# Cross-attention with layer norms and a quantised SiLU-gated feed-forward block

A Trainium2 kernel in raw Bass, and a series of changes to it. Each change is traced through the code, then its result is given.

The kernel attends from 8 batches of 56 queries over 1500 context rows in 12 tiles of 125 per batch, then projects, normalises and runs a quantised gated feed-forward block. Each engine has its own instruction stream, and named semaphores are the only ordering between streams. PE writes scores and projections into eight PSUM banks, grouped as `p_sw`, `p_m` and `p_n`, which are reused for many purposes. ACT and DVE empty these banks, while GpSimd computes low-order remainders and powers from SBUF. Every wait names a count, so its meaning depends on the order in which earlier instructions raise that semaphore.

## The inputs

The reference program's inputs, by name, type and shape:

~~~text
x: float32 [8, 56, 128]
ctx_768: float32 [8, 1500, 96]
L0_xattn_Wq: float32 [128, 512]
L0_xattn_Wk: float32 [96, 512]
L0_xattn_Wv: float32 [96, 512]
L0_xattn_Wout: float32 [512, 128]
L0_xattn_bout: float32 [128]
L0_ffn_clip_x: float32 [1]
L0_ffn_clip_down: float32 [1]
L0_ffn_w_gate: float32 [352, 128]
L0_ffn_w_up: float32 [352, 128]
L0_ffn_w_down: float32 [128, 352]
~~~

## The kernel

This version passes the check below. Parts that the changes do not touch are left out, as marked.

~~~python
import concourse.bass as bass
from concourse import mybir
from contextlib import ExitStack
F32 = mybir.dt.float32
F32R = mybir.dt.float32r
BF16 = mybir.dt.bfloat16
I8 = mybir.dt.int8
ACT = mybir.ActivationFunctionType
ALU = mybir.AluOpType
AX = mybir.AxisListType
B, S, D = 8, 56, 128
M, C = 1500, 96
H, DH = 8, 64
F = 352
KT = 125
T = M // KT
HQ = H * S
G = 4
GQ = HQ // G
MC = 500
NM = M // MC
CHUNKS = G * NM
PAIRS = B // 2
TOK = 2 * S
ALLTOK = B * S
LAG = 3
LO_POOL = tuple(range(0, T, 2))
LO_DVE = tuple(range(1, T, 2))
HALF_T = T // 2
THIRD_T = T // 3
FIRST_CHUNK_PLAN = (0, 0, 1, 0, 1, 2, 2, 2, 2, 2)
FULL_HEADS = 2
LOOP_QUERIES = ((4, 5), (6,), (7,))
HP = H // 2
RING = 4
SCALE = DH ** -0.5
EPS = 1e-5
QMAX = 127.0
CTX_ROWS = (slice(0, 112), slice(112, KT))
PACKED = [(g, j) for g in range(2) for j in range(3)]
HALVES = [slice(0, ALLTOK // 2), slice(ALLTOK // 2, ALLTOK)]
FT = [(0, 128), (128, 128), (256, 96)]
def chunks_at(b, t):
    if t >= T - 2:
        return [(b + 2, t - (T - 2))] if b + 2 < B else []
    if b + 1 >= B:
        return []
    if b == 0:
        return [(1, c) for c in range(sum(FIRST_CHUNK_PLAN[:t]), sum(FIRST_CHUNK_PLAN[:t + 1]))]
    if b == B - 2:
        return [(b + 1, c) for c in ((2, 3) if t == 0 else (t + 3,) if t + 3 < CHUNKS else ())]
    return [(b + 1, t + 2)]
def lo_before(n, tiles):
    return len(tiles) * (n // T) + sum(t < n % T for t in tiles)
def program(nc, x_d, ctxT_d, ctx_d, wqkT_d, wvT_d, wout_d, misc_d, wg_d, wu_d, wd_d, out_d):
    stack = ExitStack()
    with stack:
        def sb(name, shape, dt=F32):
            return stack.enter_context(nc.sbuf_tensor(name, shape, dt))
        def ps(name, cols=512, dt=F32):
            return stack.enter_context(nc.psum_tensor(name, [128, cols], dt))
        def sem(name):
            return stack.enter_context(nc.semaphore(name))
# ... lines 64 to 134 left out
        warm = sb("warm", [1, 2])
        filler = sb("filler", [128, 1], BF16)
        q_full = [buf[0:C, j, TOK:ALLTOK] for buf in (silu, hh) for j in range(3)]
        p_sw = ps("p_sw", 2 * 512)
        p_m = ps("p_m", NM * 512)
        p_n = ps("p_n", NM * 512)
        p_s = [p_sw[:, 512 * i:512 * i + 512] for i in range(2)]
        p_mb = [p_m[:, 512 * i:512 * i + 512] for i in range(NM)]
        p_nb = [p_n[:, 512 * i:512 * i + 512] for i in range(NM)]
        p_o, p_x = p_nb[0:2], p_nb[2]
        q_banks = [p_s[1], p_s[0], p_mb[0], p_mb[1], p_o[1], p_mb[2], p_mb[1], p_o[1]]
        qk_banks = [p_s, p_nb[0:2], p_s, p_s]
        first_q = [bank[0:C, 2 * TOK * k:2 * TOK * (k + 1)] for bank, k in ((p_x, 0), (p_x, 1), (p_s[0], 0), (p_s[1], 0))]
        g0_banks = [p_x, p_o[1]]
        g_banks = [None, p_x, p_s[1]]
        u0_banks = [p_mb[0], p_s[0]]
        u2_banks = [p_mb[2], p_o[0]]
        u_banks = p_mb
        xh_banks = [p_o[0], p_s[1]]
        y_banks = [p_o[0], p_o[1]]
        names = """
            x0_loaded x_loaded vo_loaded misc_loaded ffn_loaded filler_made warm_made ident_made consts_made ones_made minus_made minus_copied
            ln_step ln0_step pow_made xn_made xn3_made xnT_made xnT_copied wqk_made wqk_copied wvo_made wvo_copied clip_exp clip_step
            first_q_made first_q_hi_made first_q_full_made ctxT0_hi_made ctxT0_rest_made ctxT1_hi_made first_ctxT_lo_made first_ctx_hi_made
            first_q_lo_made first_max_made xn0_made shift_made xb_made q_made q_hi_made q_full_made q_lo_made last_q_lo_made row_made ctxT_hi_made ctxT_lo_made ctx_hi_made ctx_lo_made
# ... lines 160 to 173 left out
        block = stack.enter_context(nc.Block())
        def pair0(tile, heads):
            return tile[0:C, 0:2, heads.start * S:heads.stop * S].rearrange("p b (h i) -> p h b i", i=S)
        def by_batch(bank):
            return bank.rearrange("p (h b i) -> p h b i", b=2, i=S)
        def key_piece(k):
            return slice(k * MC, (k + 1) * MC)
        def wait_ctxT_hi(eng, b, k):
            if b == 0 and k == 0:
                eng.wait_ge(s.ctxT0_hi_made, 1)
            elif b == 0:
                eng.wait_ge(s.ctxT0_rest_made, k)
            elif b == 1:
                eng.wait_ge(s.ctxT1_hi_made, k + 1)
            else:
                eng.wait_ge(s.ctxT_hi_made, NM * (b - 2) + k + 1)
        def wait_ctxT_lo(eng, b):
            if b == 0:
                eng.wait_ge(s.first_ctxT_lo_made, NM)
            else:
                eng.wait_ge(s.ctxT_lo_made, NM * b)
        def wait_ctxT_in(eng, b):
            if b % 2:
                eng.wait_ge(ctxT_loaded[1], 16 * (b // 2 + 1))
            else:
                eng.wait_ge(ctxT_loaded[0], 16 * (b // 2))
        @block.sync
        def _(sp):
            def load_ctxT(b):
                sp.dma_start(ctxT_in[b % 2][:, :], ctxT_d[b, :, :]).then_inc(ctxT_loaded[b % 2], 16)
            def load_ctx(b):
                for rows in CTX_ROWS:
                    sp.dma_start(ctx_in[b % 2][rows, :, :].rearrange("k t c -> k (t c)"), ctx_d[b, rows, :])\
                        .then_inc(ctx_loaded[b % 2], 16)
            def move_max(b, g):
                sp.wait_ge(s.max_made, G * (b - 1) + g + 1)
                sp.dma_start(q_hi[C:C + 1, b, g * GQ:(g + 1) * GQ].bitcast(F32),
                             maxima[b % 2][:, g:g + 1]).then_inc(max_moved[b % 2], 16)
# ... lines 212 to 247 left out
            sp.wait_ge(s.y_step, 2)
            sp.dma_start(out_d[:, HALVES[0]], y[:, HALVES[0]]).then_inc(s.out_stored, 16)
            sp.wait_ge(s.out_stored, 32)
        @block.gpsimd
        def _(pool):
# ... lines 253 to 275 left out
            pool.wait_ge(s.pow_made, 4)
            pool.tensor_scalar(nt[:, three], nt[:, three], 3.0, None, ALU.subtract).then_inc(s.pow_made, 1)
            pool.wait_ge(s.pow_made, 5)
            pool.tensor_tensor(rstd[:, three], nt[:, three], rstd[:, three], ALU.mult).then_inc(s.pow_made, 1)
            pool.wait_ge(s.pow_made, 6)
            pool.tensor_tensor(nt[:, three], minus_mean[:, three], rstd[:, three], ALU.mult).then_inc(s.shift_made, 1)
            pool.wait_ge(s.shift_made, 1)
            pool.tensor_scalar(xn[:, 3, :], x_in[:, 3, :], mv[:, 3, 0:1], rstd[:, 3:4], ALU.subtract, ALU.mult).then_inc(s.xn3_made, 1)
            pool.wait_ge(s.ctxT0_hi_made, 1)
            pool.wait_ge(s.ctxT0_rest_made, 2)
            for k in range(NM):
                pool.tensor_tensor(ctxT_lo[0][:, key_piece(k)], ctxT_in[0][:, key_piece(k)], ctxT_hi[0][0:C, key_piece(k)],
                                   ALU.subtract).then_inc(s.first_ctxT_lo_made, 1)
            pool.wait_ge(s.first_q_full_made, G)
            def split_first_q_lo(b):
                pool.tensor_tensor(q_lo[:, b, :], e_full[0:C, b, :], q_hi[0:C, b, :], ALU.subtract)\
                    .then_inc(s.first_q_lo_made, 1)
                pool.wait_ge(s.first_q_lo_made, b + 1)
            split_first_q_lo(0)
            pool.wait_ge(ctx_loaded[0], 32)
            pool.tensor_copy(ctx_hi[0][:, :, 0:C], ctx_in[0][:, :, :]).then_inc(s.first_ctx_hi_made, 1)
            pool.wait_ge(s.first_ctx_hi_made, 1)
            def split_q_lo(h):
                pool.wait_ge(s.q_full_made, h + 1)
                pool.tensor_tensor(q_lo[:, 2:B, h * S:(h + 1) * S],
                                   q_full[h].rearrange("p (b i) -> p b i", i=S),
                                   q_hi[0:C, 2:B, h * S:(h + 1) * S], ALU.subtract).then_inc(s.q_lo_made, 1)
                pool.wait_ge(s.q_lo_made, h + 1)
            def split_ctxT_lo(b, k):
                wait_ctxT_hi(pool, b, k)
                if k == 0 and b >= 2:
                    pool.wait_ge(s.scored, T * (b - 1))
                pool.tensor_tensor(ctxT_lo[b % 2][:, key_piece(k)], ctxT_in[b % 2][:, key_piece(k)],
                                   ctxT_hi[b % 3][0:C, key_piece(k)], ALU.subtract).then_inc(s.ctxT_lo_made, 1)
                pool.wait_ge(s.ctxT_lo_made, NM * (b - 1) + k + 1)
            def split_ctx_lo(b, k):
                if b:
                    pool.wait_ge(s.ctx_hi_made, 2 * (b - 1) + (1 if k == 0 else 2))
                if k == 0 and b >= 2:
                    pool.wait_ge(s.pv_done, T * (b - 1))
                tiles = slice(k * THIRD_T, (k + 1) * THIRD_T)
                pool.tensor_tensor(ctx_lo[b % 2][:, tiles, :], ctx_in[b % 2][:, tiles, :], ctx_hi[b % 2][:, tiles, 0:C],
                                   ALU.subtract).then_inc(s.ctx_lo_made, 1)
                pool.wait_ge(s.ctx_lo_made, 3 * b + k + 1)
            for k in range(2):
                split_ctx_lo(0, k)
            for n in range(T * B):
# ... lines 323 to 354 left out
                if b in (3, 5) and t == 2:
                    p = (b - 3) // 2
                    pool.wait_ge(s.veps2_made, p + 1)
                    pool.tensor_tensor(rstd2[:, :], veps2[:, :], minus_half[:, 0:1], ALU.pow)\
                        .then_inc(s.pow2_made, 1)
# ... lines 360 to 375 left out
            pool.tensor_scalar(late_nt[:, :], late_rstd[:, :], late_rstd[:, :], late_veps[:, :], ALU.mult, ALU.mult)\
                .then_inc(s.late_pow, 1)
            pool.wait_ge(s.veps2_made, PAIRS - 1)
            pool.tensor_tensor(rstd2[:, :], veps2[:, :], minus_half[:, 0:1], ALU.pow).then_inc(s.pow2_made, 1)
            pool.wait_ge(s.silu_made, 3)
            pool.wait_ge(s.up2_made, 1)
# ... lines 382 to 384 left out
        def _(act):
# ... lines 386 to 388 left out
            def copy_wqk(j, banks):
                act.wait_ge(s.wqk_made, j + 1)
                act.activation(wqk[:, :, j, :], banks[:, 0:1024].rearrange("d (k c) -> d k c", k=2)[:, :, 0:C], ACT.Copy)\
                    .then_inc(s.wqk_copied, 1)
            def split_first_q(g):
                act.wait_ge(s.first_q_made, g + 1)
                heads = slice(2 * g, 2 * g + 2)
                act.activation(pair0(q_hi, heads), by_batch(first_q[g]), ACT.Copy).then_inc(s.first_q_hi_made, 1)
                act.activation(pair0(e_full, heads), by_batch(first_q[g]), ACT.Copy).then_inc(s.first_q_full_made, 1)
            copy_wqk(0, p_sw)
            act.wait_ge(s.xnT_made, 1)
            act.activation(xnT[:, 0:TOK], p_mb[2][:, 0:TOK], ACT.Copy, scale=-0.5).then_inc(s.xnT_copied, 1)
            split_first_q(0)
            copy_wqk(1, p_n)
            def normalised(p):
                act.activation(xn[:, p, :], x_in[:, p, :], ACT.Identity, bias=nt[:, p:p + 1], scale=rstd[:, p:p + 1])\
                    .then_inc(s.xn_made, 1)
            split_first_q(1)
            act.wait_ge(s.wqk_made, 3)
            act.activation(wqk[:, :, 2:HP, :].rearrange("d k j c -> d k (j c)"),
                           p_sw[:, 0:1024].rearrange("d (k c) -> d k c", k=2)[:, :, 0:2 * C], ACT.Copy).then_inc(s.wqk_copied, 1)
            act.wait_ge(s.shift_made, 1)
            for g in range(2, G):
                normalised(g - 1)
                split_first_q(g)
            act.wait_ge(s.xnT_made, 2)
            act.activation(xnT[:, TOK:ALLTOK], p_s[0][:, 0:ALLTOK - TOK], ACT.Copy, scale=-0.5).then_inc(s.xnT_copied, 1)
            def row_copy():
                act.wait_ge(s.row_made, 1)
                act.activation(q_hi[C:C + 1, 0, 2 * GQ:HQ], p_mb[2][C:C + 1, 2 * GQ:HQ], ACT.Copy).then_inc(max_moved[0], 32)
            def split_q(h):
                q_psum = q_banks[h][0:C, TOK:ALLTOK]
                act.wait_ge(s.q_made, h + 1)
                act.activation(q_hi[0:C, 2:B, h * S:(h + 1) * S], q_psum.rearrange("p (b i) -> p b i", i=S), ACT.Copy)\
                    .then_inc(s.q_hi_made, 1)
                if h < FULL_HEADS:
                    act.activation(q_full[h], q_psum, ACT.Copy).then_inc(s.q_full_made, 1)
            def ctxT1_hi(k):
                if k == 0:
                    wait_ctxT_in(act, 1)
                act.activation(ctxT_hi[1][0:C, key_piece(k)], ctxT_in[1][:, key_piece(k)], ACT.Copy)\
                    .then_inc(s.ctxT1_hi_made, 1)
# ... lines 431 to 436 left out
            def split_ctxT_hi(b, k):
                if k == 0:
                    wait_ctxT_in(act, b)
                    if b >= 3:
                        act.wait_ge(s.scored, T * (b - 2))
                act.activation(ctxT_hi[b % 3][0:C, key_piece(k)], ctxT_in[b % 2][:, key_piece(k)], ACT.Copy)\
                    .then_inc(s.ctxT_hi_made, 1)
            def split_ctx_hi(b, k):
                if k == 0:
                    act.wait_ge(ctx_loaded[b % 2], 32 * (b // 2 + 1))
                    if b >= 2:
                        act.wait_ge(s.pv_done, T * (b - 1))
                tiles = slice(k * HALF_T, (k + 1) * HALF_T)
                act.activation(ctx_hi[b % 2][:, tiles, 0:C], ctx_in[b % 2][:, tiles, :], ACT.Copy)\
                    .then_inc(s.ctx_hi_made, 1)
            for n in range(T * B):
# ... lines 453 to 457 left out
                if b == 2 and t in (1, 2, 5):
                    j = t // 2
                    act.activation(wvo[C:128, :, j, :], wvo[32 * j:32 * j + 32, :, 3, :], ACT.Copy).then_inc(s.wvo_copied, 1)
                if b == 1 and t == 2:
                    act.wait_ge(s.misc_loaded, 16)
# ... lines 463 to 471 left out
                else:
                    if b == 1 and t == 11:
                        act.wait_ge(s.wvo_made, 1)
                        for par, bank in enumerate((p_o[0], p_x)):
                            act.activation(wvo[0:C, :, par::2, :], bank[0:C, 0:HP * D].rearrange("p (g j c) -> p g j c", g=2, c=D),
                                           ACT.Copy).then_inc(s.wvo_copied, 1)
                    if n == LO_DVE[0]:
                        act.wait_ge(s.first_max_made, G)
# ... lines 480 to 496 left out
            for k in range(2):
                blocks = slice(k * (HQ // 64), (k + 1) * (HQ // 64))
                act.wait_ge(s.inverted, k + 1)
                act.activation(inv_t[32:64, blocks], inv_t[0:32, blocks], ACT.Copy).then_inc(s.inv_second, 1)
            act.wait_ge(s.late_projected, 1)
            act.activation(x1[:, PAIRS - 2, :], p_o[0][0:TOK, 0:D], ACT.Copy).then_inc(s.late_kept, 1)
            act.activation(warm[:, :], sig127[0:1, :], ACT.Silu)
            act.wait_ge(s.shift2_made, 1)
            act.activation(x1_now[:, :], p_x[0:TOK, 0:D], ACT.Identity, bias=shift2[:, :], scale=0.5)\
                .then_inc(s.last_centred, 1)
            for k, dst in enumerate((wgT[:, :], wuT[:, :], wdT[:, :, :])):
                src = p_mb[k].bitcast(BF16)
                if k == 2:
                    act.wait_ge(s.late_x_made, 1)
                    act.wait_ge(s.late_pow, 3)
                    act.activation(xh[:, PAIRS - 2, :], late_x[:, :], ACT.Copy, scale=late_rstd[:, :]).then_inc(s.late_xh_made, 1)
                act.wait_ge(s.wT_made, k + 1)
                if k < 2:
                    act.activation(dst, src[:, 0:F], ACT.Copy).then_inc(s.wT_copied, 1)
                else:
                    act.activation(dst[:, 0:2, :], src[:, 0:2 * D].rearrange("p (f n) -> p f n", n=D), ACT.Copy)
                    act.activation(dst[0:96, 2, :], src[0:96, 2 * D:3 * D], ACT.Copy).then_inc(s.wT_copied, 1)
            act.wait_ge(s.x1T_made, 1)
            act.activation(x1T[:, :], p_s[0][:, 0:ALLTOK], ACT.Copy).then_inc(s.x1T_copied, 1)
            act.wait_ge(s.xmax_step, 5)
            others = HALVES[1]
            act.activation(x8[:, others], xh_banks[1][:, others], ACT.Copy, scale=xs[:, 2:3]).then_inc(s.x8_made, 1)
            act.wait_ge(s.xscale_made, 1)
            for k, cols in enumerate(HALVES):
# ... lines 526 to 537 left out
            act.wait_ge(s.hs_made, 1)
            act.activation(h8[:, 1, :], hh[:, 1, 0:ALLTOK], ACT.Copy, scale=hs[:, 2:3]).then_inc(s.h8_made, 1)
            act.wait_ge(s.h8_made, 1)
            for cols in HALVES:
                act.activation(hq[:, 1, cols], h8[:, 1, cols], ACT.Copy).then_inc(s.h1_quantised, 1)
            act.wait_ge(s.y_step, 3)
            act.dma_start(out_d[:, HALVES[1]], y[:, HALVES[1]]).then_inc(s.out_stored, 16)
        @block.vector
        def _(dve):
# ... lines 547 to 554 left out
            dve.wait_ge(s.ln0_step, 2)
            dve.tensor_scalar(veps[:, 0:1], mv[:, 0, 1:2], EPS, None, ALU.add).then_inc(s.ln0_step, 1)
            dve.wait_ge(s.x_loaded, 16)
            for p in range(1, PAIRS):
# ... lines 559 to 575 left out
            dve.tensor_scalar(minus_mean[:, 1:PAIRS], mv[:, 1:PAIRS, 0], -1.0, None, ALU.mult)
            dve.tensor_scalar(veps[:, 1:PAIRS], mv[:, 1:PAIRS, 1], EPS, None, ALU.add).then_inc(s.ln_step, 1)
            dve.wait_ge(first_ctxT_loaded[0], 16)
            dve.tensor_copy(ctxT_hi[0][0:C, key_piece(0)], ctxT_in[0][:, key_piece(0)]).then_inc(s.ctxT0_hi_made, 1)
# ... lines 580 to 582 left out
            def first_max(g):
                dve.wait_ge(s.max_scored, NM * (g + 1))
                banks = (p_m, p_n)[g % 2][0:GQ, :].rearrange("p (k c) -> p k c", k=NM)
                dve.reduce_max(maxima[0][:, g:g + 1], banks[:, :, 0:MC], AX.XY).then_inc(s.first_max_made, 1)
            def split_q_lo(h):
                dve.wait_ge(s.q_hi_made, h + 1)
                heads_q = slice(h * S, (h + 1) * S)
                dve.tensor_tensor(q_lo[:, 2:B, heads_q],
                                  q_banks[h][0:C, TOK:ALLTOK].rearrange("p (b i) -> p b i", i=S),
                                  q_hi[0:C, 2:B, heads_q], ALU.subtract).then_inc(s.last_q_lo_made, 1)
            def chunk(b, c):
                dve.wait_ge(s.max_scored, CHUNKS * b + c + 1)
                dve.reduce_max(chunk_max[:, c // NM, c % NM:c % NM + 1], p_mb[c % NM][0:GQ, 0:MC], AX.X)\
                    .then_inc(s.chunk_max_made, 1)
            def group(b, g):
                dve.wait_ge(s.chunk_max_made, CHUNKS * (b - 1) + NM * g + NM)
                dve.reduce_max(maxima[b % 2][:, g:g + 1], chunk_max[:, g, :], AX.X).then_inc(s.max_made, 1)
            for g in range(G):
                first_max(g)
            def e_lo_from_psum(n):
                k = n % RING
                dve.wait_ge(s.exp_made, 2 * n + 2)
                dve.tensor_tensor(e_lo[:, k, :], p_x[0:KT, 0:HQ], e_hi[:, k, :], ALU.subtract).then_inc(s.lo_dve_made, 1)
            def normalise(b, par, step):
                done = 5 * b
                if step == 0:
                    dve.wait_ge(s.pv_done, T * b + T)
                    dve.transpose(den_t[:, :], p_o[par][C:128, 0:HQ]).then_inc(s.norm_step, 1)
                elif step == 1:
                    dve.wait_ge(s.norm_step, done + 1)
# ... lines 613 to 638 left out
                def columns(k, cols, blocks, heads):
                    dve.transpose(den_t[:, cols], p_o[1][C:128, cols]).then_inc(step[k], 1)
                def invert(k, cols, blocks, heads):
                    dve.wait_ge(step[k], 1)
                    dve.reciprocal(inv_t[0:32, blocks], den_t[:, cols].rearrange("p (k j) -> p k j", j=32)[:, :, 0])\
                        .then_inc(s.inverted, 1)
                def rows(k, cols, blocks, heads):
                    dve.wait_ge(s.inverted, k + 1)
                    dve.wait_ge(s.inv_second, k + 1)
                    dve.wait_ge(s.inv_third, k + 1)
                    dve.transpose(inv[:, cols], inv_t[:, blocks].unsqueeze(2).to_broadcast([C, n_blocks, 32]))\
                        .then_inc(step[k], 1)
                def scale(first, n_heads):
                    cols = slice(first * S, (first + n_heads) * S)
                    dve.tensor_tensor(attn[0:C, first // 4, first % 4:first % 4 + n_heads, 1, :],
                                      p_o[1][0:C, cols].rearrange("p (h i) -> p h i", i=S),
                                      inv[:, cols].rearrange("p (h i) -> p h i", i=S), ALU.mult)\
                        .then_inc(s.last_attn_made, 1)
# ... lines 657 to 669 left out
            def residual(p, step):
# ... lines 671 to 680 left out
                elif step == 2:
                    dve.wait_ge(s.ln2_step, 2 * p + 1)
                    dve.tensor_scalar(x1[:, p, :], x1_now[:, :], 1.0, None, ALU.mult).then_inc(s.x1_kept, 1)
                    dve.bn_aggr(mv2[:, :], stats2[:, :]).then_inc(s.ln2_step, 1)
                else:
                    dve.wait_ge(s.ln2_step, 2 * p + 2)
                    dve.tensor_scalar(veps2[:, :], mv2[:, 1:2], EPS, None, ALU.add).then_inc(s.veps2_made, 1)
            def layernorm2(p):
                dve.tensor_scalar(x1_now[:, :], x1_now[:, :], mv2[:, 0:1], None, ALU.subtract)\
                    .then_inc(s.x_centred, 1)
                dve.wait_ge(s.pow2_made, 4 * p + 4)
                dve.wait_ge(s.x_centred, p + 1)
                dve.tensor_scalar(xh[:, p, :], x1_now[:, :], rstd2[:, :], -0.5, ALU.mult, ALU.mult).then_inc(s.xh_made, 1)
# ... lines 694 to 696 left out
            def quantise_weights(step):
                if step == 0:
                    dve.wait_ge(s.ffn_loaded, 80)
                    for k, w in ((0, wg), (3, wu)):
                        dve.reduce_max(wmax[:, k:k + 2], w[:, 0:2, :], AX.X, apply_absolute_value=True)
                        dve.reduce_max(wmax[0:96, k + 2:k + 3], w[0:96, 2, :], AX.X, apply_absolute_value=True)
                    dve.reduce_max(wmax[:, 6:7], wd[:, :], AX.X, apply_absolute_value=True).then_inc(s.w_step, 1)
                elif step == 1:
                    dve.wait_ge(s.w_step, 2)
                    dve.tensor_scalar(wscale[:, :], wmax[:, :], 1.0 / QMAX, None, ALU.mult).then_inc(s.w_step, 1)
                    dve.wait_ge(s.w_step, 3)
                    dve.reciprocal(winv[:, :], wscale[:, :]).then_inc(s.w_step, 1)
                elif step < 4:
                    dve.wait_ge(s.w_step, 4)
                    for w, q, r, cols in (jobs[0:3], jobs[3:])[step - 2]:
                        dve.tensor_scalar(w8[0:w.shape[0], cols], w, r, None, ALU.mult).then_inc(s.w_step, 1)
                else:
                    for n in (range(4), range(4, 7))[step - 4]:
# ... lines 715 to 717 left out
            for b in range(B):
# ... lines 719 to 721 left out
                for t in range(T):
# ... lines 723 to 752 left out
                    if b == B - 1 and t == 6:
                        dve.reduce_max(xmax[:, 0:2], xh[:, 0:2, :], AX.X, apply_absolute_value=True).then_inc(s.xmax3_step, 1)
                    if b == B - 1 and t == 8:
                        dve.wait_ge(s.xmax3_step, 1)
                        dve.reduce_max(xmax[:, 3:4], xmax[:, 0:2], AX.X).then_inc(s.xmax3_step, 1)
                    if b == B - 1 and t == 9:
                        dve.wait_ge(s.xmax3_step, 2)
                        dve.tensor_scalar(xmax[:, 2:3], xmax[:, 3:4], -1.0, None, ALU.mult).then_inc(s.xmax_step, 1)
            e_lo_from_psum(T * B - 1)
            normalise_last()
            late = PAIRS - 2
            dve.wait_ge(s.late_kept, 1)
            dve.bn_stats(late_stats[:, :], x1[:, late, :]).then_inc(s.late_step, 1)
            dve.wait_ge(s.late_step, 1)
            dve.bn_aggr(late_mv[:, :], late_stats[:, :]).then_inc(s.late_step, 1)
            dve.wait_ge(s.late_step, 2)
            dve.tensor_scalar(late_veps[:, :], late_mv[:, 1:2], EPS, None, ALU.add).then_inc(s.late_veps_made, 1)
            dve.tensor_scalar(late_x[:, :], x1[:, late, :], late_mv[:, 0:1], -0.5, ALU.subtract, ALU.mult)\
                .then_inc(s.late_x_made, 1)
            dve.wait_ge(s.late_x_made, 1)
            dve.reduce_max(late_max[:, :], late_x[:, :], AX.X, apply_absolute_value=True).then_inc(s.late_step, 1)
            dve.wait_ge(s.projected, PAIRS - 1)
            dve.bn_stats(stats2[:, :], p_x[0:TOK, 0:D]).then_inc(s.ln2_step, 1)
            dve.wait_ge(s.ln2_step, 2 * PAIRS - 3)
            dve.bn_aggr(mv2[:, :], stats2[:, :]).then_inc(s.ln2_step, 1)
            dve.wait_ge(s.ln2_step, 2 * PAIRS - 2)
            dve.tensor_scalar(shift2[:, :], mv2[:, 0:1], -0.5, None, ALU.mult).then_inc(s.shift2_made, 1)
            dve.tensor_scalar(veps2[:, :], mv2[:, 1:2], EPS, None, ALU.add).then_inc(s.veps2_made, 1)
            dve.wait_ge(s.late_pow, 2)
            dve.scalar_tensor_tensor(late_rstd[:, :], late_nt[:, :], 3.0, late_rstd[:, :], ALU.subtract, ALU.mult)\
                .then_inc(s.late_pow, 1)
            dve.wait_ge(s.last_centred, 1)
            dve.reduce_max(xmax1[:, :], x1_now[:, :], AX.X, apply_absolute_value=True).then_inc(s.xmax_step, 1)
            dve.wait_ge(s.xmax_step, 1)
            dve.wait_ge(s.late_pow, 3)
            dve.wait_ge(s.late_step, 3)
            dve.scalar_tensor_tensor(xmax[:, 2:3], late_max[:, :], late_rstd[:, :], xmax[:, 2:3], ALU.mult, ALU.min)\
                .then_inc(s.late_step, 1)
            dve.wait_ge(s.pow2_made, 4 * (PAIRS - 2) + 1)
            newton_one(dve, rstd2[:, :], nt2[:, :], veps2[:, :], s.ln2_step, 2 * (PAIRS - 1))
            dve.wait_ge(s.xmax_step, 2)
            dve.wait_ge(s.late_step, 4)
            dve.scalar_tensor_tensor(xmax[:, 3:4], xmax1[:, :], rstd2[:, :], xmax[:, 2:3], ALU.mult, ALU.min)\
                .then_inc(s.xmax_step, 1)
            dve.tensor_scalar(xh[:, PAIRS - 1, :], x1_now[:, :], rstd2[:, :], -1.0, ALU.mult, ALU.mult)\
                .then_inc(s.xh_made, 1)
            dve.tensor_copy(x1[:, PAIRS - 1, :], p_x[0:TOK, 0:D]).then_inc(s.x1_kept, 1)
            dve.wait_ge(s.xmax_spread, 1)
            dve.reduce_max(xs[:, 1:2], p_mb[0][:, 0:TOK], AX.X).then_inc(s.xmax_step, 1)
            dve.wait_ge(s.xmax_step, 4)
            dve.reciprocal(xs[:, 2:3], xs[:, 1:2]).then_inc(s.xmax_step, 1)
            own, others = HALVES
            dve.wait_ge(s.xmax_step, 5)
            dve.wait_ge(s.xhT_made, 1)
            dve.tensor_scalar(x8[:, own], xh_banks[0][:, own], xs[:, 2:3], None, ALU.mult).then_inc(s.xmax_step, 1)
            dve.wait_ge(s.xmax_step, 6)
            dve.tensor_copy(xq[:, own], x8[:, own]).then_inc(s.x_quantised, 1)
            dve.tensor_scalar(xscale[:, :], wscale[:, 0:6], xs[:, 1:2], None, ALU.mult).then_inc(s.xscale_made, 1)
            dve.wait_ge(s.x8_made, 1)
            dve.tensor_copy(xq[:, others], x8[:, others]).then_inc(s.x_quantised, 1)
            def multiply(f, bank, cols, n_silu, n_up):
                fn = FT[f][1]
                dve.wait_ge(s.up_made, n_up)
                dve.wait_ge(s.silu_made, n_silu)
                dve.scalar_tensor_tensor(hh[0:fn, f, cols], bank[0:fn, cols], xscale[0:fn, 3 + f:4 + f],
                                         silu[0:fn, f, cols], ALU.mult, ALU.mult).then_inc(s.h_made, 1)
            for k, cols in enumerate(HALVES):
                multiply(0, u0_banks[k], cols, k + 1, k + 1)
            multiply(2, u2_banks[0], own, 3, 3)
            dve.wait_ge(s.h_made, 2)
            dve.reduce_max(h_flat[:, 3 * ALLTOK:3 * ALLTOK + 1], hh[:, 0, :], AX.X, apply_absolute_value=True).then_inc(s.h_step, 1)
            multiply(1, u_banks[1], slice(0, ALLTOK), 4, 4)
            dve.wait_ge(s.h_made, 4)
            dve.wait_ge(s.last_h_made, 1)
            dve.wait_ge(s.h_step, 1)
            dve.reduce_max(hmax1[:, :], h_flat[:, ALLTOK:3 * ALLTOK + 1], AX.X, apply_absolute_value=True)\
                .then_inc(s.hmax_ready, 1)
            dve.wait_ge(s.hmax_spread, 1)
            dve.reduce_max(hs[:, 1:2], p_o[0][:, 0:128], AX.X).then_inc(s.h_step, 1)
            dve.wait_ge(s.h_step, 2)
            dve.reciprocal(hs[:, 2:3], hs[:, 1:2]).then_inc(s.hs_made, 1)
            dve.wait_ge(s.hs_made, 1)
            for f in (0, 2):
                fn = FT[f][1]
                dve.tensor_scalar(h8[0:fn, f, :], hh[0:fn, f, 0:ALLTOK], hs[0:fn, 2:3], None, ALU.mult).then_inc(s.h_step, 1)
            dve.wait_ge(s.h_step, 4)
            for cols in HALVES:
                for f in (0, 2):
                    fn = FT[f][1]
                    dve.tensor_copy(hq[0:fn, f, cols], h8[0:fn, f, cols]).then_inc(s.h_quantised, 1)
            dve.tensor_tensor(hs[:, 0:1], hs[:, 1:2], wscale[:, 6:7], ALU.mult).then_inc(s.y_step, 1)
            dve.wait_ge(s.y_step, 1)
            for k, cols in enumerate(HALVES):
                dve.wait_ge(s.y_made, k + 1)
                dve.scalar_tensor_tensor(y[:, cols], y_banks[k][:, 0:ALLTOK // 2], hs[:, 0:1], x1T[:, cols],
                                         ALU.mult, ALU.add).then_inc(s.y_step, 1)
        @block.tensor
        def _(pe):
            def busy(n, bank, cols=512):
                for _ in range(n):
                    pe.matmul(bank[:, 0:cols], filler[:, :].to_broadcast([128, 128]),
                              filler[:, :].to_broadcast([128, cols]), start=True, stop=True)
            pe.wait_ge(s.filler_made, 1)
            busy(7, p_x)
            def weights_qk(j):
                if j < HP - 1:
                    pe.wait_ge(qk_loaded[j], 16)
                if j == 2:
                    pe.wait_ge(s.wqk_copied, 1)
                at = C if j == HP - 1 else 0
                for k in range(2):
                    rows = slice(k * DH, (k + 1) * DH)
                    last = pe.matmul(qk_banks[j][k][:, at:at + C], wqkT[rows, j, 0:D], wqkT[rows, j, D:D + C], start=True, stop=True)
                return last
# ... lines 867 to 871 left out
            busy(5, p_x, 128)
            def first_max_chunks(g):
                pe.wait_ge(s.first_q_hi_made, g + 1)
                if g >= 2:
                    pe.wait_ge(s.first_max_made, g - 1)
                for k in range(NM):
                    if g == 1 and k == 2:
                        pe.wait_ge(s.first_q_full_made, 2)
                    if g == 0:
                        wait_ctxT_hi(pe, 0, k)
                    pe.matmul((p_mb, p_nb)[g % 2][k][0:GQ, 0:MC], q_hi[0:C, 0, g * GQ:(g + 1) * GQ],
                              ctxT_hi[0][0:C, key_piece(k)], start=True, stop=True).then_inc(s.max_scored, 1)
# ... lines 884 to 909 left out
            def scores_hi(n):
                b, t = divmod(n, T)
                if t == 0:
                    pe.wait_ge(max_moved[b % 2], 16 * G * (b // 2 + 1))
                pe.matmul(p_s[n % 2][0:KT, 0:HQ], ctxT_hi[b % 3][:, t * KT:(t + 1) * KT], q_hi[:, b, :], start=False, stop=True)\
                    .then_inc(s.scored, 1)
# ... lines 916 to 940 left out
            def project(p):
                pe.wait_ge(s.attn_made, 2 * p + 2)
                if p == 0:
                    pe.wait_ge(s.wvo_copied, 5)
                for n, (g, j) in enumerate(PACKED):
                    last = pe.matmul(p_o[1][0:TOK, 0:D], attn[:, g, j, :, :].rearrange("c b i -> c (b i)"), wvo[:, g, j, :],
                                     start=(n == 0), stop=(n == 5))
                last.then_inc(s.projected, 1)
            def project_late(p):
                pe.wait_ge(s.attn_made, B - 1)
                pe.matmul(p_o[0][0:TOK, 0:D], ident[0:TOK, 0:TOK], xb[:, p, :], start=True, stop=False)
                for n, (g, j) in enumerate(PACKED):
                    last = pe.matmul(p_o[0][0:TOK, 0:D], attn_late[:, g, j, :, :].rearrange("c b i -> c (b i)"),
                                     wvo[:, g, j, :], start=False, stop=(n == 5))
                last.then_inc(s.late_projected, 1)
            def project_last(p):
                pe.wait_ge(s.lo_dve_made, len(LO_DVE) * B)
                pe.wait_ge(s.x1_made, PAIRS - 2)
                pe.matmul(p_x[0:TOK, 0:D], ident[0:TOK, 0:TOK], xb[:, p, :], start=True, stop=False)
                for h in range(H):
                    pe.wait_ge(s.last_attn_made, 1 + h // 2)
                    last = pe.matmul(p_x[0:TOK, 0:D], attn[0:C, h // 4, h % 4, :, :].rearrange("c b i -> c (b i)"),
                                     wvo[0:C, h // 4, h % 4, :], start=False, stop=(h == H - 1))
                last.then_inc(s.projected, 1)
            def weights_vo():
                pe.wait_ge(s.vo_loaded, 32)
                pe.wait_ge(s.attn_made, 1)
                pe.wait_ge(s.lo_dve_made, lo_before(T + 11, LO_DVE))
                for j in range(HP):
                    for k, bank in enumerate((p_o[0], p_x)):
                        rows = slice(k * DH, (k + 1) * DH)
                        last = pe.matmul(bank[0:C, j * D:(j + 1) * D], wvT[rows, j, :], wout[rows, j, :],
                                         start=True, stop=True)
                last.then_inc(s.wvo_made, 1)
            def transpose_weights(k):
                o = p_mb[k].bitcast(BF16)
                for f, (f0, fn) in enumerate(FT):
                    if k < 2:
                        last = pe.transpose(o[:, f0:f0 + fn], (wg_q, wu_q)[k][0:fn, f, :], ident16[0:fn, 0:fn])
                    else:
                        last = pe.transpose(o[0:fn, f * D:(f + 1) * D], wd_q[:, f0:f0 + fn], ident16[:, :])
                last.then_inc(s.wT_made, 1)
            def query(h):
                if h == 0:
                    pe.wait_ge(s.first_q_full_made, G)
                elif h == 1:
                    pe.wait_ge(s.xnT_copied, 2)
                elif h < 4:
                    pe.wait_ge(s.first_max_made, G - 1)
                elif h == 4:
                    pe.wait_ge(s.first_max_made, G)
                elif h >= 6:
                    pe.wait_ge(s.last_q_lo_made, h - 4)
                pe.matmul(q_banks[h][0:C, TOK:ALLTOK], wqk[:, h % 2, h // 2, :], xnT[:, TOK:ALLTOK], start=True, stop=True)\
                    .then_inc(s.q_made, 1)
            def row(g):
                return pe.matmul(p_mb[2][C:C + 1, g * GQ:(g + 1) * GQ], maxima[0][:, g:g + 1], ident[0:GQ, 0:GQ],
                                 start=True, stop=True)
            def first_queries(g):
                for k in range(2):
                    last = pe.matmul(first_q[g][:, k * TOK:(k + 1) * TOK], wqk[:, k, g, :], xnT[:, 0:TOK], start=True, stop=True)
                last.then_inc(s.first_q_made, 1)
            pe.wait_ge(s.wqk_copied, 1)
            pe.wait_ge(s.xnT_copied, 1)
            first_queries(0)
            weights_qk(1).then_inc(s.wqk_made, 1)
            busy(2, p_s[0], 128)
            first_max_chunks(0)
            pe.wait_ge(s.wqk_copied, 2)
            pe.wait_ge(s.first_q_full_made, 1)
            first_queries(1)
            weights_qk(2)
            weights_qk(3).then_inc(s.wqk_made, 1)
            first_max_chunks(1)
            pe.wait_ge(s.wqk_copied, 3)
            first_queries(2)
            first_queries(3)
            first_max_chunks(2)
            pe.wait_ge(s.first_q_full_made, 3)
            pe.wait_ge(s.xn_made, 2)
            pe.wait_ge(s.xn3_made, 1)
            for p in range(1, PAIRS):
                last = pe.transpose(p_s[0][:, (p - 1) * TOK:p * TOK], xn[:, p, :], ident[0:TOK, 0:TOK])
            last.then_inc(s.xnT_made, 1)
            first_max_chunks(3)
            pe.wait_ge(s.xnT_copied, 2)
            query(0)
            query(1)
            query(2)
            pe.wait_ge(s.first_max_made, G - 1)
            row(2)
            pe.wait_ge(s.first_max_made, G)
            row(3).then_inc(s.row_made, 1)
            query(3)
            pe.wait_ge(s.ones_made, 2)
            pe.wait_ge(s.minus_made, 1)
            scores_lo(0)
# ... lines 1038 to 1090 left out
            def gate(f):
                f0, fn = FT[f]
                pe.matmul(g_banks[f][0:fn, 0:ALLTOK], wgT[:, f0:f0 + fn], xq[:, :], start=True, stop=True)\
                    .then_inc(s.gate_made, 1)
# ... lines 1095 to 1100 left out
            for k in (1, 0):
                last = pe.matmul(u2_banks[k][0:96, HALVES[k]], wuT[:, 256:F], xq[:, HALVES[k]], start=True, stop=True)
            last.then_inc(s.up_made, 1)
            pe.wait_ge(s.silu_made, 1)
            gate(1)
            pe.matmul(u_banks[1][:, 0:ALLTOK], wuT[:, 128:256], xq[:, :], start=True, stop=True).then_inc(s.up_made, 1)
            pe.wait_ge(s.silu_made, 2)
            busy(11, p_o[1])
            pe.wait_ge(s.hmax_ready, 1)
            pe.matmul(p_o[0][:, 0:128], hmax1[:, 0:1].to_broadcast([128, 128]), ident_sig[1][:, :],
                      start=True, stop=True).then_inc(s.hmax_spread, 1)
            busy(7, p_o[1])
            for k, cols in enumerate(HALVES):
                pe.wait_ge(s.h_quantised, 2 * k + 1)
                pe.matmul(y_banks[k][:, 0:ALLTOK // 2], wdT[:, 0, :], hq[:, 0, cols], start=True, stop=False)
                pe.wait_ge(s.h1_quantised, k + 1)
                pe.matmul(y_banks[k][:, 0:ALLTOK // 2], wdT[:, 1, :], hq[:, 1, cols], start=False, stop=False)
                pe.wait_ge(s.h_quantised, 2 * k + 2)
                pe.matmul(y_banks[k][:, 0:ALLTOK // 2], wdT[0:96, 2, :], hq[0:96, 2, cols], start=False, stop=True)\
                    .then_inc(s.y_made, 1)
def newton_one(dve, r, t, v, step, n):
    dve.scalar_tensor_tensor(t, r, r, v, ALU.mult, ALU.mult).then_inc(step, 1)
    dve.wait_ge(step, n + 1)
    dve.scalar_tensor_tensor(r, t, 3.0, r, ALU.subtract, ALU.mult).then_inc(step, 1)
    dve.wait_ge(step, n + 2)
def kernel(x, ctx_768, L0_xattn_Wq, L0_xattn_Wk, L0_xattn_Wv, L0_xattn_Wout, L0_xattn_bout,
           L0_ffn_clip_x, L0_ffn_clip_down, L0_ffn_w_gate, L0_ffn_w_up, L0_ffn_w_down):
    import numpy as np
    from concourse import bacc
    from concourse.bass_utils import run_bass_kernel_spmd
# ... lines 1131 to 1148 left out
    args = [nc.dram_tensor(k, v.shape, mybir.dt.from_np(v.dtype), kind="ExternalInput").ap() for k, v in arrays.items()]
    out = nc.dram_tensor("out_d", (D, ALLTOK), F32, kind="ExternalOutput").ap()
# ... lines 1151 to 1155 left out
~~~

## The check

Each version is built for the chip and then run in the instruction-level simulator with its race detector on. The run must end, and the outputs must be finite and agree with the reference within bounds. A version can fail by a data race (a PSUM bank conflict among them), a semaphore race, a deadlock, NaN or inf, wrong values, a read of memory that it has not written, or a refusal by the build. The simulator fills memory that was never written with NaN and refuses most reads of bytes that still belong to an earlier tile.

## Change 1, to the kernel above

~~~diff
--- before.py
+++ after.py
@@ -1022,6 +1022,7 @@
             for p in range(1, PAIRS):
                 last = pe.transpose(p_s[0][:, (p - 1) * TOK:p * TOK], xn[:, p, :], ident[0:TOK, 0:TOK])
             last.then_inc(s.xnT_made, 1)
+            first_max_chunks(2)
             first_max_chunks(3)
             pe.wait_ge(s.xnT_copied, 2)
             query(0)
@@ -1110,12 +1111,13 @@
             pe.matmul(p_o[0][:, 0:128], hmax1[:, 0:1].to_broadcast([128, 128]), ident_sig[1][:, :],
                       start=True, stop=True).then_inc(s.hmax_spread, 1)
             busy(7, p_o[1])
+            pe.wait_ge(s.h_quantised, 1)
             for k, cols in enumerate(HALVES):
-                pe.wait_ge(s.h_quantised, 2 * k + 1)
                 pe.matmul(y_banks[k][:, 0:ALLTOK // 2], wdT[:, 0, :], hq[:, 0, cols], start=True, stop=False)
+            for k, cols in enumerate(HALVES):
                 pe.wait_ge(s.h1_quantised, k + 1)
                 pe.matmul(y_banks[k][:, 0:ALLTOK // 2], wdT[:, 1, :], hq[:, 1, cols], start=False, stop=False)
-                pe.wait_ge(s.h_quantised, 2 * k + 2)
+                pe.wait_ge(s.h_quantised, k + 2)
                 pe.matmul(y_banks[k][:, 0:ALLTOK // 2], wdT[0:96, 2, :], hq[0:96, 2, cols], start=False, stop=True)\
                     .then_inc(s.y_made, 1)
 def newton_one(dve, r, t, v, step, n):
~~~

The change issues `first_max_chunks(2)` once more after the `xn` transposes, and regroups the final matmuls so that both halves of `wdT[:, 0, :]` run behind one wait. Two things are to be checked: whether each `max_scored` count awaited by `first_max` and `chunk` still stands for the matmuls they read, and whether the new `h_quantised` thresholds cover every slice of `hq` read after them.

`first_max_chunks(2)` writes the three banks of `p_m` and adds 3 to `max_scored`. The calls for groups 0, 1 and 2 bring it to 9, where `first_max(2)` wakes and reduces `p_m` on DVE. The added call rewrites those banks. Its waits, `first_q_hi_made` at 3 and `first_max_made` at `g - 1` = 1, were already met by the earlier call, and the waits between the two calls are on ACT and GpSimd. Nothing holds PE until `first_max_made` is 3, so PE writes a bank that DVE may be reading, which the Trainium skill's page "PSUM — Partial Sum Buffer" calls a collision. The repeat also supplies counts 10 to 12, so `first_max(3)` wakes before group 3 is scored.

DVE raises `h_quantised` in the order half 0 `f` 0, half 0 `f` 2, half 1 `f` 0, half 1 `f` 2. The wait for 1 misses `hq[:, 0, cols]` of half 1, and `k + 2` = 3 misses `f` 2 of half 1. That second fault sits in the last matmuls; the `p_m` collision comes at the start.

Verdict: it fails with a data race.

Result: the version failed with a data race.

~~~text
PsumBankConflict: PSUM bank conflict (core 0): DVE READ(p_m) and the earlier PE WRITE(p_m) both use PSUM bank 2, partitions 0-31, and nothing orders them: the earlier instruction is PE instruction #47 and engine DVE is only synchronized with PE instructions through #43. Two engines may not access one 2048-byte PSUM bank within the same 32-partition quadrant at the same time, reads included and whether or not their bytes overlap (here partitions 0-111 on PE and 0-111 on DVE): the bank is one single-ported RAM per partition and the hardware does not arbitrate. On trn2 the NEFF runs to completion and NRT reports TRAINIUM_NC_ERROR_TYPE_PSUM_COLLISION (NRT_EXEC_COMPLETED_WITH_ERR, code 1004), a colliding read can return corrupted data and a colliding Activation or DVE write is mostly dropped; measured for every pairing of a PE write, an Activation read or write and a DVE read or write in one block, clean across quadrants and across banks. Order the two with a semaphore wait, or put them on different banks. (neuron-cc's scheduler fences such pairs, in a pass concourse does not run; Tile serializes the accesses to each PSUM bank.)
[cut]
~~~

## Change 2, to the kernel above

~~~diff
--- before.py
+++ after.py
@@ -144,7 +144,7 @@
         p_o, p_x = p_nb[0:2], p_nb[2]
         q_banks = [p_s[1], p_s[0], p_mb[0], p_mb[1], p_o[1], p_mb[2], p_mb[1], p_o[1]]
         qk_banks = [p_s, p_nb[0:2], p_s, p_s]
-        first_q = [bank[0:C, 2 * TOK * k:2 * TOK * (k + 1)] for bank, k in ((p_x, 0), (p_x, 1), (p_s[0], 0), (p_s[1], 0))]
+        first_q = [bank[0:C, 2 * TOK * k:2 * TOK * (k + 1)] for bank in (p_x, p_s[1]) for k in range(2)]
         g0_banks = [p_x, p_o[1]]
         g_banks = [None, p_x, p_s[1]]
         u0_banks = [p_mb[0], p_s[0]]
@@ -286,7 +286,7 @@
             for k in range(NM):
                 pool.tensor_tensor(ctxT_lo[0][:, key_piece(k)], ctxT_in[0][:, key_piece(k)], ctxT_hi[0][0:C, key_piece(k)],
                                    ALU.subtract).then_inc(s.first_ctxT_lo_made, 1)
-            pool.wait_ge(s.first_q_full_made, G)
+            pool.wait_ge(s.first_q_full_made, 3)
             def split_first_q_lo(b):
                 pool.tensor_tensor(q_lo[:, b, :], e_full[0:C, b, :], q_hi[0:C, b, :], ALU.subtract)\
                     .then_inc(s.first_q_lo_made, 1)
@@ -410,9 +410,11 @@
             act.wait_ge(s.shift_made, 1)
             for g in range(2, G):
                 normalised(g - 1)
-                split_first_q(g)
+                act.wait_ge(s.first_q_made, g + 1)
+                act.activation(pair0(q_hi, slice(2 * g, 2 * g + 2)), by_batch(first_q[g]), ACT.Copy).then_inc(s.first_q_hi_made, 1)
             act.wait_ge(s.xnT_made, 2)
             act.activation(xnT[:, TOK:ALLTOK], p_s[0][:, 0:ALLTOK - TOK], ACT.Copy, scale=-0.5).then_inc(s.xnT_copied, 1)
+            act.activation(pair0(e_full, slice(4, H)), by_batch(p_s[1][0:C, 0:HQ]), ACT.Copy).then_inc(s.first_q_full_made, 1)
             def row_copy():
                 act.wait_ge(s.row_made, 1)
                 act.activation(q_hi[C:C + 1, 0, 2 * GQ:HQ], p_mb[2][C:C + 1, 2 * GQ:HQ], ACT.Copy).then_inc(max_moved[0], 32)
@@ -982,7 +984,7 @@
                 last.then_inc(s.wT_made, 1)
             def query(h):
                 if h == 0:
-                    pe.wait_ge(s.first_q_full_made, G)
+                    pe.wait_ge(s.first_q_full_made, 3)
                 elif h == 1:
                     pe.wait_ge(s.xnT_copied, 2)
                 elif h < 4:
@@ -1016,7 +1018,6 @@
             first_queries(2)
             first_queries(3)
             first_max_chunks(2)
-            pe.wait_ge(s.first_q_full_made, 3)
             pe.wait_ge(s.xn_made, 2)
             pe.wait_ge(s.xn3_made, 1)
             for p in range(1, PAIRS):
~~~

The change puts the last two `first_q` groups into `p_s[1]`, merges their `e_full` copies into one after the `xnT` copy, and lowers the `first_q_full_made` waits to 3. Two things are to be checked: whether ACT's read of `first_q[2]` is ordered against `first_queries(3)` in the same bank, and whether `first_q_full_made` at 3 covers all of `e_full` and frees `p_s[1]` for `query(0)`.

The new list puts `first_q[2]` in columns 0 to 223 of `p_s[1]` and `first_q[3]` in columns 224 to 447, both on partitions 0 to 95. PE issues `first_queries(2)` and `first_queries(3)` with no wait between them, each raising `first_q_made` once. For `g` = 2, ACT runs `act.wait_ge(s.first_q_made, g + 1)`, a wait for 3, and then reads `first_q[2]`. A count of 3 says that group 2 is written; group 3's matmuls can still be writing. Disjoint columns give no protection, because a PE write and an ACT read may not share a bank and quadrant at the same time. No line orders the two.

`split_first_q(0)` and `split_first_q(1)` raise `first_q_full_made` to 2 and fill heads 0 to 3. The merged copy fills heads 4 to 7 and raises it to 3, so 3 covers all eight heads of `e_full`. It is also the last of these reads of `p_s[1]` in ACT's strict FIFO, so `query(0)` is safe. The unordered access is the one for group 2.

Verdict: it fails with a data race.

Result: the version failed with a data race.

~~~text
PsumBankConflict: PSUM bank conflict (core 0): Activation READ(p_sw) and the earlier PE WRITE(p_sw) both use PSUM bank 1, partitions 0-31, and nothing orders them: the earlier instruction is PE instruction #40 and engine Activation is only synchronized with PE instructions through #38. Two engines may not access one 2048-byte PSUM bank within the same 32-partition quadrant at the same time, reads included and whether or not their bytes overlap (here partitions 0-95 on PE and 0-95 on Activation): the bank is one single-ported RAM per partition and the hardware does not arbitrate. On trn2 the NEFF runs to completion and NRT reports TRAINIUM_NC_ERROR_TYPE_PSUM_COLLISION (NRT_EXEC_COMPLETED_WITH_ERR, code 1004), a colliding read can return corrupted data and a colliding Activation or DVE write is mostly dropped; measured for every pairing of a PE write, an Activation read or write and a DVE read or write in one block, clean across quadrants and across banks. Order the two with a semaphore wait, or put them on different banks. (neuron-cc's scheduler fences such pairs, in a pass concourse does not run; Tile serializes the accesses to each PSUM bank.)
[cut]
~~~

## Change 3, to the kernel above

~~~diff
--- before.py
+++ after.py
@@ -144,7 +144,7 @@
         p_o, p_x = p_nb[0:2], p_nb[2]
         q_banks = [p_s[1], p_s[0], p_mb[0], p_mb[1], p_o[1], p_mb[2], p_mb[1], p_o[1]]
         qk_banks = [p_s, p_nb[0:2], p_s, p_s]
-        first_q = [bank[0:C, 2 * TOK * k:2 * TOK * (k + 1)] for bank, k in ((p_x, 0), (p_x, 1), (p_s[0], 0), (p_s[1], 0))]
+        first_q = [bank[0:C, 2 * TOK * k:2 * TOK * (k + 1)] for bank in (p_x, p_s[1]) for k in range(2)]
         g0_banks = [p_x, p_o[1]]
         g_banks = [None, p_x, p_s[1]]
         u0_banks = [p_mb[0], p_s[0]]
@@ -286,7 +286,7 @@
             for k in range(NM):
                 pool.tensor_tensor(ctxT_lo[0][:, key_piece(k)], ctxT_in[0][:, key_piece(k)], ctxT_hi[0][0:C, key_piece(k)],
                                    ALU.subtract).then_inc(s.first_ctxT_lo_made, 1)
-            pool.wait_ge(s.first_q_full_made, G)
+            pool.wait_ge(s.first_q_full_made, 3)
             def split_first_q_lo(b):
                 pool.tensor_tensor(q_lo[:, b, :], e_full[0:C, b, :], q_hi[0:C, b, :], ALU.subtract)\
                     .then_inc(s.first_q_lo_made, 1)
@@ -408,11 +408,14 @@
             act.activation(wqk[:, :, 2:HP, :].rearrange("d k j c -> d k (j c)"),
                            p_sw[:, 0:1024].rearrange("d (k c) -> d k c", k=2)[:, :, 0:2 * C], ACT.Copy).then_inc(s.wqk_copied, 1)
             act.wait_ge(s.shift_made, 1)
+            normalised(1)
+            normalised(2)
+            act.wait_ge(s.first_q_made, G)
             for g in range(2, G):
-                normalised(g - 1)
-                split_first_q(g)
+                act.activation(pair0(q_hi, slice(2 * g, 2 * g + 2)), by_batch(first_q[g]), ACT.Copy).then_inc(s.first_q_hi_made, 1)
             act.wait_ge(s.xnT_made, 2)
             act.activation(xnT[:, TOK:ALLTOK], p_s[0][:, 0:ALLTOK - TOK], ACT.Copy, scale=-0.5).then_inc(s.xnT_copied, 1)
+            act.activation(pair0(e_full, slice(4, H)), by_batch(p_s[1][0:C, 0:HQ]), ACT.Copy).then_inc(s.first_q_full_made, 1)
             def row_copy():
                 act.wait_ge(s.row_made, 1)
                 act.activation(q_hi[C:C + 1, 0, 2 * GQ:HQ], p_mb[2][C:C + 1, 2 * GQ:HQ], ACT.Copy).then_inc(max_moved[0], 32)
@@ -776,8 +779,10 @@
             dve.wait_ge(s.ln2_step, 2 * PAIRS - 3)
             dve.bn_aggr(mv2[:, :], stats2[:, :]).then_inc(s.ln2_step, 1)
             dve.wait_ge(s.ln2_step, 2 * PAIRS - 2)
+            dve.tensor_scalar(veps2[:, :], mv2[:, 1:2], EPS, None, ALU.add).then_inc(s.veps2_made, 1)
             dve.tensor_scalar(shift2[:, :], mv2[:, 0:1], -0.5, None, ALU.mult).then_inc(s.shift2_made, 1)
-            dve.tensor_scalar(veps2[:, :], mv2[:, 1:2], EPS, None, ALU.add).then_inc(s.veps2_made, 1)
+            dve.wait_ge(s.late_x_made, 1)
+            dve.reduce_max(late_max[:, :], late_x[:, :], AX.X, apply_absolute_value=True).then_inc(s.late_step, 1)
             dve.wait_ge(s.late_pow, 2)
             dve.scalar_tensor_tensor(late_rstd[:, :], late_nt[:, :], 3.0, late_rstd[:, :], ALU.subtract, ALU.mult)\
                 .then_inc(s.late_pow, 1)
@@ -835,11 +840,11 @@
             for f in (0, 2):
                 fn = FT[f][1]
                 dve.tensor_scalar(h8[0:fn, f, :], hh[0:fn, f, 0:ALLTOK], hs[0:fn, 2:3], None, ALU.mult).then_inc(s.h_step, 1)
+            dve.wait_ge(s.h_step, 3)
+            dve.tensor_copy(hq[:, 0, :], h8[:, 0, :]).then_inc(s.h_quantised, 1)
             dve.wait_ge(s.h_step, 4)
             for cols in HALVES:
-                for f in (0, 2):
-                    fn = FT[f][1]
-                    dve.tensor_copy(hq[0:fn, f, cols], h8[0:fn, f, cols]).then_inc(s.h_quantised, 1)
+                dve.tensor_copy(hq[0:96, 2, cols], h8[0:96, 2, cols]).then_inc(s.h_quantised, 1)
             dve.tensor_tensor(hs[:, 0:1], hs[:, 1:2], wscale[:, 6:7], ALU.mult).then_inc(s.y_step, 1)
             dve.wait_ge(s.y_step, 1)
             for k, cols in enumerate(HALVES):
@@ -982,7 +987,7 @@
                 last.then_inc(s.wT_made, 1)
             def query(h):
                 if h == 0:
-                    pe.wait_ge(s.first_q_full_made, G)
+                    pe.wait_ge(s.first_q_full_made, 3)
                 elif h == 1:
                     pe.wait_ge(s.xnT_copied, 2)
                 elif h < 4:
@@ -1015,13 +1020,12 @@
             pe.wait_ge(s.wqk_copied, 3)
             first_queries(2)
             first_queries(3)
-            first_max_chunks(2)
-            pe.wait_ge(s.first_q_full_made, 3)
             pe.wait_ge(s.xn_made, 2)
             pe.wait_ge(s.xn3_made, 1)
             for p in range(1, PAIRS):
                 last = pe.transpose(p_s[0][:, (p - 1) * TOK:p * TOK], xn[:, p, :], ident[0:TOK, 0:TOK])
             last.then_inc(s.xnT_made, 1)
+            first_max_chunks(2)
             first_max_chunks(3)
             pe.wait_ge(s.xnT_copied, 2)
             query(0)
@@ -1110,12 +1114,13 @@
             pe.matmul(p_o[0][:, 0:128], hmax1[:, 0:1].to_broadcast([128, 128]), ident_sig[1][:, :],
                       start=True, stop=True).then_inc(s.hmax_spread, 1)
             busy(7, p_o[1])
+            pe.wait_ge(s.h_quantised, 1)
             for k, cols in enumerate(HALVES):
-                pe.wait_ge(s.h_quantised, 2 * k + 1)
                 pe.matmul(y_banks[k][:, 0:ALLTOK // 2], wdT[:, 0, :], hq[:, 0, cols], start=True, stop=False)
+            for k, cols in enumerate(HALVES):
                 pe.wait_ge(s.h1_quantised, k + 1)
                 pe.matmul(y_banks[k][:, 0:ALLTOK // 2], wdT[:, 1, :], hq[:, 1, cols], start=False, stop=False)
-                pe.wait_ge(s.h_quantised, 2 * k + 2)
+                pe.wait_ge(s.h_quantised, k + 2)
                 pe.matmul(y_banks[k][:, 0:ALLTOK // 2], wdT[0:96, 2, :], hq[0:96, 2, cols], start=False, stop=True)\
                     .then_inc(s.y_made, 1)
 def newton_one(dve, r, t, v, step, n):
~~~

The change places two `first_q` groups in `p_s[1]` with a merged `e_full` copy, reorders early PE and ACT work, adds a `late_max` reduction, and regroups the `hq` copies and final matmuls. Two things are to be checked: whether `first_q_full_made` at 3 can be reached and protects `p_s[1]` and `e_full`, and whether each `late_step` threshold still stands for the write it guards.

`split_first_q(0)` and `split_first_q(1)` raise `first_q_full_made` to 2; the merged copy of heads 4 to 7 raises it to 3. ACT first waits for `xnT_made` at 2. After `first_queries(3)`, PE reaches that signal by waiting only for `xn_made` at 2 and `xn3_made`, and both `normalised` calls precede ACT's wait for `first_q_made` at `G`. So 3 is reachable and covers eight heads. ACT reads `p_s[1]` after both groups are written, and `query(0)` overwrites it only after the merged copy.

`late_step` now counts `bn_stats` 1, `bn_aggr` 2, two `late_max` reductions 3 and 4, and `xmax[:, 2:3]` 5. The wait for 3 passes before the second reduction, but the adjacent wait for `late_pow` at 3 needs the `late_rstd` operation behind it. The wait for 4 no longer marks `xmax[:, 2:3]`; `newton_one` waits for `ln2_step` at 8, raised by an operation behind that write. DVE is strict FIFO.

`h_quantised` at 1 covers both halves of `hq[:, 0, :]`, and 2 and 3 cover the halves of `f` = 2.

Verdict: it passes the check.

Result: the version passed the check.

## Change 4, to the kernel above

~~~diff
--- before.py
+++ after.py
@@ -286,7 +286,7 @@
             for k in range(NM):
                 pool.tensor_tensor(ctxT_lo[0][:, key_piece(k)], ctxT_in[0][:, key_piece(k)], ctxT_hi[0][0:C, key_piece(k)],
                                    ALU.subtract).then_inc(s.first_ctxT_lo_made, 1)
-            pool.wait_ge(s.first_q_full_made, G)
+            pool.wait_ge(s.first_q_full_made, 3)
             def split_first_q_lo(b):
                 pool.tensor_tensor(q_lo[:, b, :], e_full[0:C, b, :], q_hi[0:C, b, :], ALU.subtract)\
                     .then_inc(s.first_q_lo_made, 1)
~~~

The change lowers the GpSimd wait before `split_first_q_lo(0)` from `G` to 3 on `first_q_full_made`. Two things are to be checked: whether every head of `e_full` that `split_first_q_lo` reads is written once `first_q_full_made` reaches 3, and whether every head of `q_hi` it reads is ordered before it by that wait or an earlier one.

`split_first_q(g)` on ACT writes heads `2 * g` and `2 * g + 1` of `e_full` and then raises `first_q_full_made` by 1. A count of 3 stands for groups 0, 1 and 2, which are heads 0 to 5. `split_first_q_lo(0)` reads `e_full[0:C, b, :]`, all eight heads. Heads 6 and 7 come from the copy that makes the count 4, so GpSimd can read them before they are written.

`q_hi` heads 6 and 7 are written by the first copy in `split_first_q(3)`, also behind the third increment. GpSimd's earlier waits cannot cover it. ACT itself waits for `shift_made` before group 2. `ctxT0_hi_made` and `ctxT0_rest_made` are awaited by PE in `first_max_chunks(0)`, ahead of the `first_queries(3)` that group 3 needs. So all three are raised before this copy can run.

The one subtraction therefore has two unordered inputs. `e_full` is its first operand, and its missing copy is the very one that raises the count to 4.

Verdict: it fails with a data race.

Result: the version failed with a data race.

~~~text
RaceCondition: Single-core race (core 0)
READ(e_full) without proper synchronization with prior op WRITE(e_full) which is Activation instruction #16, but this READ is only synchronized with Activation instructions through #13.
Prior Instruction I-574 : ACT Activation out=[dt.float32@e_full_set+336:[[1792, 96], [56, 2], [448, 2], [1, 56]]] in=[dt.float32@p_sw_set+512:[[1024, 96], [1, 224]], 0, 1, 0] func=ActivationFunctionType.Copy  update:S[first_q_full_made]++1
Current Instruction I-208 :  PL TensorTensor wait:S[first_q_full_made]>=3 out=[dt.float32r@q_lo_set:[[3584, 96], [1, 448]]] in=[dt.float32@e_full_set:[[1792, 96], [1, 448]], dt.float32r@q_hi_set:[[3584, 96], [1, 448]]] op=AluOpType.subtract  update:S[first_q_lo_made]++1
~~~

## Change 5, on top of change 3

~~~diff
--- before.py
+++ after.py
@@ -772,8 +772,6 @@
             dve.tensor_scalar(late_veps[:, :], late_mv[:, 1:2], EPS, None, ALU.add).then_inc(s.late_veps_made, 1)
             dve.tensor_scalar(late_x[:, :], x1[:, late, :], late_mv[:, 0:1], -0.5, ALU.subtract, ALU.mult)\
                 .then_inc(s.late_x_made, 1)
-            dve.wait_ge(s.late_x_made, 1)
-            dve.reduce_max(late_max[:, :], late_x[:, :], AX.X, apply_absolute_value=True).then_inc(s.late_step, 1)
             dve.wait_ge(s.projected, PAIRS - 1)
             dve.bn_stats(stats2[:, :], p_x[0:TOK, 0:D]).then_inc(s.ln2_step, 1)
             dve.wait_ge(s.ln2_step, 2 * PAIRS - 3)
~~~

The change removes the earlier of two `late_max` reductions over `late_x`, together with its wait, leaving the one after `shift2`. Two things are to be checked: whether the `late_step` waits for 3 and 4 stand for the writes of `late_max` and `xmax[:, 2:3]`, and whether `late_x` still holds its values when the remaining reduction reads it.

In the version it starts from, DVE raises `late_step` with `bn_stats`, `bn_aggr`, two reductions and the `xmax[:, 2:3]` operation, five times in all. Without the earlier reduction the counts are `bn_stats` 1, `bn_aggr` 2, the remaining `late_max` reduction 3 and `xmax[:, 2:3]` 4. The wait for 3 stands directly before the operation that reads `late_max`. The wait for 4 stands before the one that reads `xmax[:, 2:3]` into `xmax[:, 3:4]`. Each count names exactly the write it guards, and each increment precedes its wait on DVE.

`late_x` is written once by the `tensor_scalar` that raises `late_x_made`. The remaining reduction keeps its own `dve.wait_ge(s.late_x_made, 1)`, so it reads finished values. ACT reads `late_x` as well, for `xh[:, PAIRS - 2, :]`, behind `act.wait_ge(s.late_pow, 3)`. That third increment comes from the `late_rstd` operation, which DVE issues after the reduction. The buffer must therefore hold its values beyond this point already, and the reduction reads it within that span.

Verdict: it passes the check.

Result: the version passed the check.

## Change 6, on top of change 5

~~~diff
--- before.py
+++ after.py
@@ -1018,6 +1018,8 @@
             pe.wait_ge(s.wqk_copied, 3)
             first_queries(2)
             first_queries(3)
+            first_max_chunks(2)
+            pe.wait_ge(s.first_q_full_made, 3)
             pe.wait_ge(s.xn_made, 2)
             pe.wait_ge(s.xn3_made, 1)
             for p in range(1, PAIRS):
~~~

The change adds a `first_max_chunks(2)` call and a wait for 3 on `first_q_full_made` before the `xn` transposes, keeping the later `first_max_chunks(2)`. Two things are to be checked: whether ACT can bring `first_q_full_made` to 3 without the `xnT_made` signal that follows on PE, and whether the `max_scored` counts awaited by `first_max` and `chunk` still match their matmuls.

In the version it starts from, ACT raises `first_q_full_made` to 2 in `split_first_q(0)` and `split_first_q(1)`. The third increment belongs to the merged copy `pair0(e_full, slice(4, H))`, which ACT issues after `act.wait_ge(s.xnT_made, 2)` and the second `xnT` copy. PE raises `xnT_made` to 2 with the last `xn` transpose. The added `pe.wait_ge(s.first_q_full_made, 3)` stands in front of those transposes. PE waits for ACT's third increment, ACT waits for PE's transposes, and the transposes are behind PE's wait. The circle is closed with `first_q_full_made` at 2 and `xnT_made` at 1.

The added `first_max_chunks(2)` runs before that wait and takes `max_scored` from 6 to 9. `first_max(2)` can finish, but `first_max(3)` waits for 12 and PE never issues group 3. The retained second `first_max_chunks(2)` would make 12 stand for group 2 again and rewrite `p_m` under `first_max(2)`. That fault lies behind the blocked PE wait, so the deadlock is met first.

Verdict: it deadlocks.

Result: the version deadlocked.

~~~text
DeadlockException: Deadlock detected!
simulate(): machine quiescent with 25 timeline(s) still parked — deadlock:
  core 0 I-1180: parked on SemWait { wait: SyncWait { sync_type: semaphore, id: 148, ant_name: Some("max_scored"), wait_mode: sem_ge_imm, wait_value: Some(12), wait_reg: None }, receive_overhead_ns: 7 }
  core 0 I-1182: parked on DeviceAcquire { device: Engine { engine: DVE, component: WAIT_STAGE }, role: OTHER, parts: DeviceParts { mask: 65535, mode: 0 } }
  core 0 I-1184: parked on DeviceAcquire { device: Engine { engine: DVE, component: WAIT_STAGE }, role: OTHER, parts: DeviceParts { mask: 65535, mode: 0 } }
  core 0 I-1186: parked on DeviceAcquire { device: Engine { engine: DVE, component: WAIT_STAGE }, role: OTHER, parts: DeviceParts { mask: 65535, mode: 0 } }
[cut]
~~~

## Change 7, to the kernel above

~~~diff
--- before.py
+++ after.py
@@ -776,8 +776,10 @@
             dve.wait_ge(s.ln2_step, 2 * PAIRS - 3)
             dve.bn_aggr(mv2[:, :], stats2[:, :]).then_inc(s.ln2_step, 1)
             dve.wait_ge(s.ln2_step, 2 * PAIRS - 2)
+            dve.tensor_scalar(veps2[:, :], mv2[:, 1:2], EPS, None, ALU.add).then_inc(s.veps2_made, 1)
             dve.tensor_scalar(shift2[:, :], mv2[:, 0:1], -0.5, None, ALU.mult).then_inc(s.shift2_made, 1)
-            dve.tensor_scalar(veps2[:, :], mv2[:, 1:2], EPS, None, ALU.add).then_inc(s.veps2_made, 1)
+            dve.wait_ge(s.late_x_made, 1)
+            dve.reduce_max(late_max[:, :], late_x[:, :], AX.X, apply_absolute_value=True).then_inc(s.late_step, 1)
             dve.wait_ge(s.late_pow, 2)
             dve.scalar_tensor_tensor(late_rstd[:, :], late_nt[:, :], 3.0, late_rstd[:, :], ALU.subtract, ALU.mult)\
                 .then_inc(s.late_pow, 1)
~~~

The change writes `veps2` ahead of `shift2` and adds a `late_max` reduction, with its own `late_step` increment, before the wait on `late_pow`. Two things are to be checked: whether `veps2_made` and `shift2_made` still follow the writes their waiters depend on, and whether the `late_step` wait for 4 still guarantees that `xmax[:, 2:3]` has been written.

`veps2` and `shift2` are both computed from `mv2` behind `dve.wait_ge(s.ln2_step, 2 * PAIRS - 2)`, and neither reads the other. Each increment rides on its own operation: `veps2_made` on the one that writes `veps2`, which GpSimd awaits before its `pow`, and `shift2_made` on the one that writes `shift2`, which ACT awaits before using it as `bias`. Exchanging them keeps both pairings.

`late_step` now counts `bn_stats` 1, `bn_aggr` 2, the two `late_max` reductions 3 and 4, and `xmax[:, 2:3]` 5. The wait for 4 is met before `xmax[:, 2:3]` is written, so it guarantees nothing by itself. Between that write and its reader stands `newton_one`, whose two DVE operations raise `ln2_step` to 7 and 8, each awaited. The queue is strict FIFO, so these awaited increments, which ride on operations behind that write, cover it too. The write is ordered. The second `late_max` write is ordered before its reader by `dve.wait_ge(s.late_pow, 3)`, fed by the `late_rstd` operation behind it.

Verdict: it passes the check.

Result: the version passed the check.
